# A change to a kernel

A Trainium2 kernel in raw Bass. Each change is traced through the code before it is run; then its result is given, and at the end why.

## The inputs

The reference program's inputs, by name, type and shape:

~~~text
x: float32 [16, 256, 128]
ctx_1024: float32 [16, 64, 128]
fside_BxSxS2_0: float32 [16, 256, 64]
mask_BxS2_ik0: int32 [16, 64]
mask_1x1xSxS2_ik0: int32 [1, 1, 256, 64]
mask_SxS2_bk1: bool [256, 64]
mask_BxS2_bf0: bool [16, 64]
g_xattn: float32 [4]
g_ffn: float32 [4]
L0_xattn_Wq_w: float32 [128, 128]
L0_xattn_Wq_b: float32 [128]
L0_xattn_Wk_w: float32 [128, 128]
L0_xattn_Wk_b: float32 [128]
L0_xattn_Wv_w: float32 [128, 128]
L0_xattn_Wv_b: float32 [128]
L0_xattn_Wo_w: float32 [128, 128]
L0_xattn_Wo_b: float32 [128]
L0_ffn_gate_w: float32 [8, 128]
L0_ffn_W1: float32 [8, 128, 512]
L0_ffn_b1: float32 [8, 512]
L0_ffn_W2: float32 [8, 512, 128]
L0_ffn_b2: float32 [8, 128]
L0_ffn_sW1: float32 [128, 512]
L0_ffn_sb1: float32 [512]
L0_ffn_sW2: float32 [512, 128]
L0_ffn_sb2: float32 [128]
L1_xattn_w_q: float32 [128, 128]
L1_xattn_b_q: float32 [128]
L1_xattn_w_k: float32 [128, 128]
L1_xattn_b_k: float32 [128]
L1_xattn_w_v: float32 [128, 128]
L1_xattn_b_v: float32 [128]
L1_xattn_w_o: float32 [128, 128]
L1_xattn_b_o: float32 [128]
L1_ffn_weight: float32 [128, 128]
L2_xattn_Wq: float32 [128, 128]
L2_xattn_bq: float32 [128]
L2_xattn_Wk: float32 [128, 128]
L2_xattn_bk: float32 [128]
L2_xattn_Wv: float32 [128, 128]
L2_xattn_bv: float32 [128]
L2_xattn_Wo: float32 [128, 128]
L2_xattn_bo: float32 [128]
L2_ffn_w_gate: float32 [128, 16]
L2_ffn_w_noise: float32 [128, 16]
L2_ffn_W1: float32 [16, 128, 256]
L2_ffn_b1: float32 [16, 256]
L2_ffn_W2: float32 [16, 256, 128]
L2_ffn_b2: float32 [16, 128]
L3_xattn_Wq: float32 [128, 128]
L3_xattn_bq: float32 [128]
L3_xattn_Wk: float32 [128, 128]
L3_xattn_bk: float32 [128]
L3_xattn_Wv: float32 [128, 128]
L3_xattn_bv: float32 [128]
L3_xattn_Wo: float32 [128, 128]
L3_xattn_bo: float32 [128]
L3_ffn_switch_w: float32 [128, 8]
L3_ffn_switch_b: float32 [8]
L3_ffn_w1: float32 [8, 128, 512]
L3_ffn_b1: float32 [8, 512]
L3_ffn_w2: float32 [8, 512, 128]
L3_ffn_b2: float32 [8, 128]
~~~

## The kernel

This version passes the check below. Parts that the changes do not touch are left out, as marked.

~~~python
from contextlib import ExitStack
import numpy as np
import concourse.bass as bass
from concourse import mybir
ALU = mybir.AluOpType
ACT = mybir.ActivationFunctionType
AXX = mybir.AxisListType.X
AXXY = mybir.AxisListType.XY
F32 = mybir.dt.float32
I32 = mybir.dt.int32
U32 = mybir.dt.uint32
U8 = mybir.dt.uint8
P = 128
B, S, SK, D = 16, 256, 64, 128
NH, DK = 16, 8
NT = B * S // P
# ... lines 17 to 19 left out
QT = S // P
GH = 4
NG = NH // GH
NP = NH // 2
LAYERS = 4
E0, F0 = 8, 512
CHOICES = (2, 1)
# ... lines 27 to 41 left out
NB = (LAYERS - 1) * B
NU = NB * QT
NV = 2 * DK + 2
VW = B * NP * NV
NS = 6
RT3 = 5 * HT * E0 + 2 * (HT // 2 + HT) * E0
AHEAD = 2
FIRST, FINAL = -4, NB + 6
# ... lines 50 to 54 left out
class Stage:
    def __init__(self, std=None, xn=None, xt=None, xnT=None, xs=None, kept=None, xa=None, ctx=None, kraw=None, vraw=None, kv=None, qp=None, qT=None, kblk=None, vblk=None, scores=None, mx=None, sub=None,
                 t=None, pT=None, o=None, attnT=None, y=None, x=None, esc=None, esum=None, erec=None, prob=None,
# ... lines 58 to 60 left out
        self.scores, self.mx, self.sub, self.t, self.pT, self.o = scores, mx, sub, t, pT, o
# ... lines 62 to 68 left out
ATT_STEPS = dict(kraw=B, vraw=B, kv=B, qp=B, qT=B, kblk=B, vblk=B, scores=B, mx=NT, sub=NT, esc=NT, esum=NT, erec=NT, prob=NT,
                 t=2 * NT, pT=2 * NT, o=NT, attnT=NT, y=NT, x=NT)
FFN_NAMES = "up act y x dup dact dy copied xgt xgT ye ix"
def build(nc, ins, out, sorted_x, sorted_y, sorted_z, token_y):
    ctx = ExitStack()
    with ctx:
# ... lines 75 to 82 left out
        ctxz = sb("ctxz", [P, (2 * B + 1) * SK])
        ident = sb("ident", [P, P])
        hmask = sb("hmask", [P, GH, SK])
# ... lines 86 to 90 left out
        bkm = sb("bkm", [P, LAYERS - 1, GH])
# ... lines 92 to 98 left out
        bias1 = sb("bias1", [P, B, QT, SK])
        bias2 = sb("bias2", [P, QT, SK])
        bias3 = sb("bias3", [P, B, QT, SK])
        mk1 = bias3[:, 0:B // 2].rearrange("p b t k -> p (b t k)").bitcast(I32).rearrange("p (b k) -> p b k", b=B)
        mk2 = sb("mk2", [P, QT, SK], I32)
        mk3 = sb("mk3", [P, QT, SK], U8)
        kp3 = sb("kp3", [P, B, SK], U8)
        pen3 = sb("pen3", [P, QT, SK])
# ... lines 107 to 127 left out
        kblk = sb("kblk", [P, 2, GH, SK])
# ... lines 129 to 131 left out
        pT = sb("pT", [P, 2, NP, P])
# ... lines 133 to 146 left out
        hs = pT[:, 0].rearrange("p a q -> p (a q)").rearrange("p (s f n) -> p s f n", s=2, f=F0 // P)
        yb = pT[:, 1].rearrange("p a q -> p (a q)").rearrange("p (s n) -> p s n", s=2)
        pen1, pkp = (xrows[:, k * NT // 4:(k + 1) * NT // 4, :].rearrange("p t d -> p (t d)").rearrange("p (b k) -> p b k", b=B) for k in range(2))
# ... lines 150 to 152 left out
        pTf = pT[:].rearrange("p s a q -> p (s a q)")
# ... lines 154 to 181 left out
        yslots = [late[:, k * CT:(k + 1) * CT] for k in range(3)] + [pT[:, 1].rearrange("p a q -> p (a q)")[:, k * CT:(k + 1) * CT] for k in range(2)]
# ... lines 183 to 200 left out
        psV, psB, psY = psO[:, 0, :], psO[:, 1, :], psM[:]
# ... lines 202 to 209 left out
        FF = [Stage(**stages(f"ffn{n}", dict.fromkeys(names.split(), 0), 1)[0])
# ... lines 211 to 219 left out
        s_t, s_pT, s_pv = sem("probs_turned"), sem("probs_turned_kept"), sem("values_weighted")
        s_oT, s_oN, s_rc, s_on = sem("sums_kept"), sem("outputs_turned"), sem("sums_inverted"), sem("outputs_scaled")
        s_ont, s_onT, s_y, s_res = sem("heads_turned"), sem("heads_kept"), sem("projected"), sem("attention_added")
        s_qp, s_qT, s_s, s_kv = sem("queries"), sem("queries_kept"), sem("scores"), sem("keys_values_kept")
# ... lines 224 to 229 left out
        s_full, s_free = sem("shared_bank_filled"), sem("shared_bank_read")
# ... lines 231 to 248 left out
        def tile_of(b, qt):
            return b * QT + qt
# ... lines 251 to 309 left out
        def _(sp_):
# ... lines 311 to 336 left out
                sp_.dma_start(w1[:, e], ins["w10"][e]).then_inc(ld["ffn0"], 16)
                sp_.dma_start(w2[:, e], ins["w20"][e].rearrange("(c p) h -> p c h", p=P)).then_inc(ld["ffn0"], 16)
            sp_.dma_start(mk1, ins["mk1"].partition_broadcast(P)).then_inc(ld["mask"], 16)
            sp_.dma_start(mk2[:], ins["mk2"].rearrange("(t p) k -> p t k", p=P)).then_inc(ld["mask"], 16)
            sp_.dma_start(mk3[:], ins["mk3"].rearrange("(t p) k -> p t k", p=P)).then_inc(ld["mask"], 16)
            sp_.dma_start(kp3[:], ins["kp3"].partition_broadcast(P)).then_inc(ld["mask"], 16)
            sp_.dma_start(bias1[:], ins["bias1"].rearrange("b (t p) k -> p b t k", p=P)).then_inc(ld["mask"], 16)
            sp_.dma_start(token[:], ins["token"]).then_inc(ld["blank"], 16)
            for h in range(2):
                sp_.dma_start(sorted_z[h], ins["blank"]).then_inc(ld["blank"], 16)
            sp_.dma_start(wq4[:], ins["wq4"]).then_inc(ld["ffn1"], 16)
            for e in range(E2):
                sp_.dma_start(w21[:, e], ins["w12"][e]).then_inc(ld["ffn2"], 16)
                sp_.dma_start(w22[:, e], ins["w22"][e].rearrange("(c p) h -> p c h", p=P)).then_inc(ld["ffn2"], 16)
            sp_.dma_start(b21[:], ins["b21"]).then_inc(ld["ffn2"], 16)
            sp_.dma_start(b22[:], ins["b22"].partition_broadcast(P)).then_inc(ld["ffn2"], 16)
            sp_.wait_ge(s_setup, 2)
            with sp_.Fori(0, ROWS // CT) as g:
                sp_.dma_start(sorted_x[bass.ds(g * CT, CT), :].rearrange("(t p) d -> p t d", p=P), zeros.rearrange("p (t d) -> p t d", t=CH)).then_inc(ld["zero"], 16)
# ... lines 356 to 362 stand in the diff
                sp_.dma_start(b2[:, 0:E0], ins["b23"].partition_broadcast(P)).then_inc(ld["ffn3"], 16)
                last_moe_sync(sp_)
            for c0, c1 in ((0, NC // 2), (NC // 2, NC // 2 + 2), (NC // 2 + 2, NC - 1), (NC - 1, NC)):
                sp_.wait_ge(*FF[3].x(c1))
                sp_.dma_start(out[c0 * CT:c1 * CT].rearrange("(t p) d -> p t d", p=P), x[:, c0 * CH:c1 * CH, :]).then_inc(s_out, 16)
            sp_.wait_ge(s_out, 4 * 16)
        def statistics(n, tile, count):
            for t in range(count):
                nc.vector.bn_stats(st[:, bass.ds(tile + t, 1), :], x[:, bass.ds(tile + t, 1), :]).then_inc(s_bn1 if n == 2 else s_stat, 1)
        def ln_vector(dve, n):
            q = LN[n]
            if n == 0:
                for h in range(2):
                    dve.wait_ge(ld[f"x{h}"], 16)
                    statistics(0, h * HT, HT)
            dve.wait_ge(s_stat, (LN_PLACE[n] + 1) * NT)
            even, odd = st[:, :, 0:3], st[:, :, 3:6]
            v, y, a, b_ = (vr[:, k] for k in range(4))
            done = [RN_STEPS * LN_PLACE[n]]
# ... lines 382 to 424 left out
        def units(unit, tail):
            for k in range(NT + tail):
                unit(k, k // QT, k // QT % 2, k % QT, k)
# ... lines 428 to 462 left out
        def known(k, low, high=NT + 2):
            return k is None or low <= k < high
        def att_tensor(pe, l):
# ... lines 466 to 468 left out
            def keys_values(b, s):
                nc.tensor.matmul(psM[:, S:S + SK], wat[:, l, 1, :], ctxz[:, bass.ds(b * 2 * SK + SK, SK)], start=True, stop=True)
                for h in range(2):
                    at = S + SK + h * D // 2
                    mm = nc.tensor.matmul(psM[:, at:at + D // 2], ctxz[:, b * 2 * SK + (1 - h) * SK:b * 2 * SK + (3 - h) * SK],
                                          wat[:, l, 2, h * D // 2:(h + 1) * D // 2], start=True, stop=True)
                mm.then_inc(q.kv.sem, 1)
            def scores(b, s, first):
# ... lines 477 to 480 left out
                for g in range(NG):
                    r = slice(32 * g, 32 * g + 32)
                    for qt in range(QT):
# ... lines 484 to 486 left out
            def transpose_rows(u, j, h, first):
                if not first:
                    pe.wait_ge(*q.pT(2 * u + h))
# ... lines 490 to 493 left out
            def times_values(u, s, qt, h):
                pe.wait_ge(*q.pT(2 * u + h + 1))
                for g in (2 * h, 2 * h + 1):
                    for pp in range(2):
                        a = 2 * g + pp
                        mm = nc.tensor.matmul(psO[32 * g:32 * g + 32, qt, 0:P], vblk[:, s, a, :], pT[:, qt, a, :],
# ... lines 500 to 502 left out
            def unit(u, b, s, qt, k):
                j = 2 * s + qt
                last_s = s if qt else 1 - s
                if turned_at(k - 1) is not None:
# ... lines 507 to 510 left out
                if qt == 0 and known(k, 0, NT - 2 * QT):
# ... lines 512 to 524 left out
                if turned_at(k) is not None:
                    pe.wait_ge(*q.pT(min(2 * u + 2, 2 * NT)))
# ... lines 527 to 530 left out
                if k == NT - 2 * QT:
                    pe.wait_ge(*q.vraw(B))
                    pe.wait_ge(*q.qT(B))
                if k >= NT - 2 * QT:
                    router_logits(pe, k - (NT - 2 * QT))
                if qt == 0 and known(k, 0, NT - 2 * QT):
# ... lines 537 to 558 left out
            for k in range(NT + 2):
                unit(k, k // QT, k // QT % 2, k % QT, k)
        def att_scalar(act, l):
# ... lines 562 to 574 left out
            def evac_rows(u, qt, h):
                act.wait_ge(*q.t(2 * u + h + 1))
                nc.scalar.activation(pT[:, qt, 4 * h:4 * h + 4, :].rearrange("p a q -> p (a q)"), psT[:, :], ACT.Copy).then_inc(q.pT.sem, 1)
# ... lines 578 to 580 left out
            def unit(u, b, s, qt, k):
                evac_rows(u, qt, 0)
                if qt == 0 and known(k, 0, NT - 2 * QT):
# ... lines 584 to 588 left out
                if turned_at(k) is not None:
# ... lines 590 to 625 left out
        def att_vector(dve, l, norm_chunk):
            q = AT[l]
            def score_rows(u, b, j, first, early):
# ... lines 629 to 631 left out
                nc.vector.tensor_reduce(mx[:, j, :], src.rearrange("p g (h k) -> p k g h", h=GH), AXXY, ALU.max).then_inc(q.mx.sem, 1)
# ... lines 633 to 635 left out
                for e in range(2):
                    op = nc.vector.tensor_tensor(sp[:, j, e * S * 2:(e + 1) * S * 2].rearrange("p (k g h) -> p k g h", g=NG // 2, h=GH),
                                                 src[:, 2 * e:2 * e + 2].rearrange("p g (h k) -> p k g h", h=GH),
                                                 mx[:, j, :].rearrange("p (k a c) -> p k a c", a=1, c=1).broadcast_to([P, SK, NG // 2, GH]),
# ... lines 640 to 687 left out
        def att_gpsimd(pool, l):
            q = AT[l]
            def keys(b, s, early):
# ... lines 691 to 693 left out
                nc.gpsimd.tensor_tensor(kblk[:, s, :, :], kraw[:, s, :].rearrange("p (a k) -> p a k", a=1).broadcast_to([P, GH, SK]),
# ... lines 695 to 710 left out
            def unit(u, b, s, qt, k):
                j = 2 * s + qt
                if qt == 0 and known(k, 0, NT - 2 * QT):
                    keys(b + 2, s, False)
                if qt == 1 and known(k, 0, NT - QT):
# ... lines 716 to 720 left out
                if spread_at(k) is not None:
                    spread_chunk(pool, spread_at(k))
            for b in range(2):
                keys(b, b, True)
# ... lines 725 to 874 left out
        def route_parts(dve, h):
# ... lines 876 to 888 left out
            def choose():
                dve.wait_ge(s_free, turn["logits", 2 * NC + (h + 1) * (NC // 2) - 1] + 1)
# ... lines 891 to 896 left out
            def rank():
# ... lines 898 to 900 left out
                dve.wait_ge(s_full, turn["rank", h] + 1)
# ... lines 902 to 905 left out
                nc.vector.tensor_tensor(cnt, ps[:, 0], upto[:, src, hh - 1:hh + HT - 1], ALU.add).then_inc(s_free, 1)
# ... lines 907 to 910 left out
            def place_rows():
# ... lines 912 to 915 left out
                dve.wait_ge(s_free, turn["rank", h] + 1)
# ... lines 917 to 1050 left out
        def moe_scalar(act, r, keep_last=None):
# ... lines 1052 to 1066 left out
            for g in range(GROUPS[r]):
                for t in range(group_size(r, g)):
                    j = first_tile(r, g) + t
                    gelu(j)
                    if r == 0 and KEYS_TILE < j <= KEYS_TILE + GH:
# ... lines 1072 to 1100 left out
        def moe_vector(dve, r, take_last=None, choose_second=None, rank_second=None, place_second=None, second_gates=None):
# ... lines 1102 to 1114 left out
                nc.vector.tensor_copy(wcopy[:, j % 4, 1], w2[:, bass.ds(e, 1), :, :].rearrange("p a f n -> p (a f) n")).then_inc(q.copied.sem, 1)
            def output_of_one(g, t):
                n = group_size(1, g)
                dve.wait_ge(*q.y(first_tile(1, g) + t + 1))
                if t == 0:
                    dve.wait_ge(*q.copied(first_tile(1, g) + n))
                    dve.wait_ge(s_ys[g % YS], scattered(g % YS, g))
                nc.vector.tensor_tensor(yslots[g % YS][:, t * P:(t + 1) * P], moe_out[1][:, (first_tile(1, g) + t) % 2, t * P:(t + 1) * P], b2copy[:, g % 2, t, :], ALU.add).then_inc(q.ye.sem, 1)
            def outputs(g):
                s, n = g % 2, group_size(r, g)
                dve.wait_ge(*q.y(first_tile(r, g) + n))
                dve.wait_ge(*q.copied(first_tile(r, g) + n))
                if r:
                    if g >= YS:
                        dve.wait_ge(s_ys[g % YS], scattered(g % YS, g))
                    nc.vector.tensor_tensor(yslots[g % YS][:, 0:n * P], moe_out[r][:, s, 0:n * P], b2copy[:, s, 0:n].rearrange("p t d -> p (t d)"), ALU.add).then_inc(q.ye.sem, 1)
                    return
                if g > 1:
                    dve.wait_ge(s_st[r][s], g // 2 * 16)
                nc.vector.tensor_tensor(yb[:, s, 0:n * P], moe_out[r][:, s, 0:n * P], b2copy[:, s, 0:n].rearrange("p t d -> p (t d)"), ALU.add).then_inc(q.ye.sem, 1)
# ... lines 1135 to 1141 stand in the diff
            ahead = 4 if r else 3
            for j in range(ahead):
                copy_weights(j)
            if r:
                take_last()
                choose_second()
            n = GROUPS[r]
            m = n - (1 if r == 0 else 0) - NC // 2
            for g in range(n):
                if m <= g < m + NC // 2:
                    if r == 0 and g == m:
                        gates_vector(dve)
                    if r:
                        combine_last(dve, 0, g - m)
                    else:
                        combine(dve, 0, 0, g - m)
                if r and g >= SINGLE:
                    for t in range(group_size(r, g)):
                        for j in range(ahead, min(first_tile(r, g) + t + 4, TOTAL[r])):
# ... lines 1161 to 1176 left out
        def penalties(pool):
# ... lines 1178 to 1183 left out
            for qt in range(QT):
                nc.gpsimd.tensor_tensor(bias1[:, :, qt, :], bias1[:, :, qt, :], pen1, ALU.add).then_inc(s_pen, 1)
                nc.gpsimd.tensor_tensor(bias3[:, :, qt, :], pkp, pen3[:, qt, :].rearrange("p (a k) -> p a k", a=1).broadcast_to([P, B, SK]),
                                        ALU.add).then_inc(s_pen, 1)
            pool.wait_ge(s_pen, 8)
        def fetch(pool, r, c, part):
            nch = CHOICES[r]
            nt, s, k = CH * nch, c % 2, c // 2
            if k and part[0] == 0:
                pool.wait_ge(s_ga[r][s], k * nt * 16)
            if r == 0 and c >= NC // 2 and part[0] == 0:
                pool.wait_ge(*FF[0].x(NC + c - NC // 2 + 1))
            at = c * nt % NT
            for m in part:
                nc.gpsimd.indirect_dma_start(fetched[:, at + m, :], None, sorted_y[0:SHARED * CT if c < NC // 2 else TOTAL[0] * P], bass.IndirectOffsetOnAxis(rows[:, c * nt + m:c * nt + m + 1], 0)).then_inc(s_ga[r][s], 16)
# ... lines 1199 to 1203 left out
        def moe_gpsimd(pool, r):
# ... lines 1205 to 1215 left out
            for t in range(NT):
                for m in range(CHOICES[0]):
                    at = t * CHOICES[0] + m
                    nc.gpsimd.indirect_dma_start(sorted_x, bass.IndirectOffsetOnAxis(rows[:, at:at + 1], 0), xrows[:, t, :], None).then_inc(s_sc[0][t // HT], 16)
# ... lines 1220 to 1260 left out
        def setup_tensor(pe):
            pe.wait_ge(s_tw, 1)
            for l in range(1, LAYERS):
                at = psM[:, l * D:(l + 1) * D]
                nc.tensor.matmul(at, bvc[:, l - 1:l].broadcast_to([P, P]), wat[:, l, 3, :], start=True, stop=False)
                nc.tensor.matmul(at, ones1[:, :], bo[:, l, :], start=False, stop=True)
            nc.tensor.matmul(psM[:, 0:1], mmean[:, :], wab[:, 0:1], start=True, stop=True).then_inc(s_ws, 1)
        def setup_vector(dve):
# ... lines 1269 to 1275 left out
            at = 2 * (LAYERS - 1) + 1
            nc.vector.tensor_scalar(gc2[:, :], tg[:, LAYERS + 2:LAYERS + 3].broadcast_to([P, E2]), low * top, None, ALU.mult).then_inc(s_four, 1)
            dve.wait_ge(s_four, at + 1)
            nc.vector.tensor_scalar(gc2[:, 1:2], tg[:, LAYERS + 2:LAYERS + 3], top, None, ALU.mult).then_inc(s_four, 1)
            dve.wait_ge(s_four, at + 2)
# ... lines 1281 to 1283 left out
            for e in range(1, E2):
                dve.wait_ge(s_four, at + 2 + E2 + e)
                nc.vector.scalar_tensor_tensor(b2c[:], b22[:, e, :], gc2[:, e:e + 1], b2c[:], ALU.mult, ALU.add).then_inc(s_four, 1)
        FOUR_SET = 2 * (LAYERS - 1) + 1 + 2 + 1 + E2 + E2 - 1
        def layer(n):
            return 1 + n // B
        def query_norm(n):
            return (n + 4) // 2 if n % 2 == 0 and 0 <= (n + 4) // 2 < NB // 2 else None
        def ffn_norm(n):
            return (n - 4) // 2 if n % 2 == 0 and 0 <= (n - 4) // 2 < 3 * B // 2 else None
        def keys_at(n):
            return {-3: (1, 0), 0: (1, 1), 2: (2, 0), 4: (2, 1), 14: (3, 0), 16: (3, 1)}.get(n)
# ... lines 1296 to 1298 left out
        def combine_at(n):
            return n - 2 if 0 <= n - 2 < NC else None
# ... lines 1301 to 1304 left out
        def ternary_at(n):
            return (n - 7) // 2 if n % 2 and 0 <= (n - 7) // 2 < B // 2 else None
# ... lines 1307 to 1311 left out
        CLOSING, OWN_SHIFT = 2 * NC + NC // 2 - 1, NU - 2
        def quick(c):
            return c is not None and c > 2 * NC + 1
        def behind(c):
            return quick(c) and c != CLOSING
        def logits_at(n):
# ... lines 1318 to 1323 left out
            return c if c < 3 * NC and behind(c) else None
        def normalise_ffn(n):
            return ffn_norm(n) if quick(ffn_norm(n)) else None if quick(ffn_norm(n - 1)) else ffn_norm(n - 1)
        def turn_ffn(n):
            return ffn_norm(n - 1) if quick(ffn_norm(n - 1)) else None if quick(ffn_norm(n - 2)) else ffn_norm(n - 2)
        def scatter_at(n):
            return {NB - 2: range(0, 12), NB: range(12, 16)}.get(n)
        RANK_AT = NB - 4
        RANK_TILE, PLACE_TILE = 4, 7
        KEYS_TILE, FIRST_TILE, ROWS_TILE = 58, 67, 69
        turn = {("keys", 1, 0): 0, ("query", 0): 1}
        normed = {("query", 0): 0}
        for n in range(FIRST, FINAL):
            if logits_at(n) is not None and not quick(logits_at(n)):
                turn["logits", logits_at(n)] = len(turn)
            for kind, c in (("query", query_norm(n - 1)), ("ffn", turn_ffn(n))):
                if c is not None and not (kind == "ffn" and behind(c)) and (kind, c) != ("query", 0):
                    normed[kind, c] = len(normed)
                    turn[kind, c] = len(turn)
            if keys_at(n) and keys_at(n) != (1, 0):
                turn[("keys",) + keys_at(n)] = len(turn)
            if values_at(n):
                turn[("values",) + values_at(n)] = len(turn)
            if quick(logits_at(n)):
                turn["logits", logits_at(n)] = len(turn)
            if behind(turn_ffn(n)):
                normed["ffn", turn_ffn(n)] = len(normed)
                turn["ffn", turn_ffn(n)] = len(turn)
            if ternary_at(n) is not None:
                turn["ternary", ternary_at(n)] = len(turn)
            if down_at(n) is not None:
                turn["down", down_at(n)] = len(turn)
            if combine_at(n) is not None:
                turn["fetched", combine_at(n)] = len(turn)
            if n == RANK_AT:
                turn["rank", 0] = len(turn)
        turn["rank", 1] = len(turn)
        def precomputed(kind, c):
            return kind == "query" and c < NC // 2
        inverse = {}
        for n in range(FIRST, FINAL):
            count = len(set(inverse.values()))
            for kind, c in (("query", query_norm(n)), ("ffn", ffn_norm(n))):
                if c is not None and not precomputed(kind, c):
                    inverse[kind, c] = count
        def inverted(n):
            chunks = sorted(c % NC for c in (query_norm(n), ffn_norm(n)) if c is not None)
            return slice(chunks[0], chunks[-1] + 1, max(chunks[-1] - chunks[0], 1)), len(chunks)
        place = {}
        for n in range(FIRST, FINAL):
            both = [(kind, c) for kind, c in (("query", query_norm(n)), ("ffn", ffn_norm(n))) if c is not None]
            for use in both:
                place[use] = sorted(c % NC for _, c in both).index(use[1] % NC)
        def vals(l, b, p):
            at = (b * NP + p) * NV
            return valsZ[l][:, at:at + 32]
        def keysof(l):
            return keysZ[l].rearrange("p (b j k) -> p b j k", b=B, j=GH)
        def normed_rows(use):
            kind, c = use
            if kind == "ffn" and c >= 2 * NC:
# ... lines 1385 to 1388 left out
        def early_keys_tensor(pe):
            pe.wait_ge(s_four, FOUR_SET)
            nc.tensor.matmul(psY, wat[:, 1, 1, :], ctx3[:, 1:1 + B:2, :], start=True, stop=True).then_inc(s_full, 1)
        def early_keys_scalar(act, j):
            if j == 0:
                act.wait_ge(s_full, turn["keys", 1, 0] + 1)
            op = nc.scalar.activation(keysof(1)[:, 0:8, j, :], psY.rearrange("p (b k) -> p b k", b=8), ACT.Identity, bias=bkm[:, 0, j:j + 1], scale=hmask[:, j, 0:1])
            if j == GH - 1:
                op.then_inc(s_free, 1)
        def early_norm_scalar(act, tiles):
            if tiles[0] == 0:
                act.wait_ge(s_first, 1)
            for t in tiles:
                op = nc.scalar.activation(normed_rows(("query", 0))[:, t, :], x[:, t, :], ACT.Identity, bias=lnb0[:, 0, t:t + 1], scale=lnr0[:, 0, t:t + 1])
            if tiles[-1] == CH - 1:
                op.then_inc(s_xn, 1)
        def early_rows_tensor(pe):
            pe.wait_ge(s_xn, 1)
            pe.wait_ge(s_free, turn["query", 0])
            for t in range(CH):
                mm = nc.tensor.transpose(psY[:, t * P:(t + 1) * P], normed_rows(("query", 0))[:, t, :], ident[:])
            mm.then_inc(s_full, 1)
        def early_rows_scalar(act):
            act.wait_ge(s_full, turn["query", 0] + 1)
            nc.scalar.activation(xq[0], psY, ACT.Copy).then_inc(s_free, 1)
        def stream_tensor(pe):
            def take_bank(use):
                if turn[use]:
                    pe.wait_ge(s_free, turn[use])
            def keys(l, h):
                take_bank(("keys", l, h))
                nc.tensor.matmul(psB, wat[:, l, 1, :], ctx3[:, 1 + h * B:1 + (h + 1) * B:2, :], start=True, stop=True).then_inc(s_full, 1)
            def values(l, g):
# ... lines 1422 to 1424 left out
                mm.then_inc(s_full, 1)
            def norm_rows(use):
                pe.wait_ge(s_xn, normed[use] + 1)
                take_bank(use)
                for t in range(CH):
                    mm = nc.tensor.transpose(psB[:, t * P:(t + 1) * P], normed_rows(use)[:, t, :], ident[:])
                mm.then_inc(s_full, 1)
            def logits(c):
                pe.wait_ge(s_free, turn["ffn", c] + 1)
# ... lines 1434 to 1436 left out
                mm.then_inc(s_full, 1)
            def ranks(h):
# ... lines 1439 to 1442 left out
                nc.tensor.matmul(psB[:, HT * E0:2 * HT * E0], onesm[:, :], oh, start=True, stop=True).then_inc(s_full, 1)
            def queries(n):
                pe.wait_ge(s_free, turn["query", n // 2] + 1)
                if n > AHEAD + 2:
                    pe.wait_ge(s_res, n - AHEAD - 2)
                nc.tensor.matmul(psY[:, 0:S], wat[:, layer(n), 0, :], xq[n // 2 % 2][:, n % 2 * S:n % 2 * S + S], start=True, stop=True).then_inc(s_qp, 1)
            def scores(n):
                pe.wait_ge(s_qT, n + 1)
                pe.wait_ge(s_free, turn["keys", layer(n), n % B // 8] + 1)
                if n:
                    pe.wait_ge(s_add, 2 * n)
                if up_at(n - AHEAD) is not None:
                    pe.wait_ge(s_relu, 4 * (up_at(n - AHEAD) + 1))
                kb = keysof(layer(n))
                for qt in range(QT):
                    for g in range(NG):
                        r = slice(32 * g, 32 * g + 32)
                        mm = nc.tensor.matmul(psS[:, g, qt * 256:qt * 256 + 256], qTs[r, n % 2, qt * P:(qt + 1) * P],
                                              kb[r, n % B].rearrange("p j k -> p (j k)"), start=True, stop=True)
                mm.then_inc(s_s, 1)
            def turn_probs(u, h):
                if h == 0:
                    pe.wait_ge(s_shift, u + 1)
                if u or h:
                    pe.wait_ge(s_pT, 2 * u + h)
                for i in range(4):
# ... lines 1469 to 1487 stand in the diff
                pe.wait_ge(s_oT, n + 1)
                for k in range(4):
                    mm = nc.tensor.transpose(psV[:, k * P:(k + 1) * P], oTs[:, k * P:(k + 1) * P], ident[:])
# ... lines 1491 to 1505 stand in the diff
            def ternary(c):
                pe.wait_ge(s_free, turn["ffn", c] + 1)
                take_bank(("ternary", c))
                for t in range(CH):
                    mm = nc.tensor.matmul(psB[:, t * P:(t + 1) * P], xf[c % 2][:, t * P:(t + 1) * P], wq4[:], start=True, stop=True)
                mm.then_inc(s_full, 1)
            def four_up(i, n):
                c = B // 2 + i // 2
                pe.wait_ge(s_free, turn["ffn", c] + 1)
                pe.wait_ge(s_add, min(2 * (n + AHEAD), NU))
                if i:
                    pe.wait_ge(s_relu, 4 * i)
                for k in range(4):
                    e, f = 2 * (i % 2) + k // 2, k % 2
                    nc.tensor.matmul(psS[:, k, :], w21[:, e, f * P:(f + 1) * P], xf[c % 2], start=True, stop=True).then_inc(s_up, 1)
            def four_down(i):
                pe.wait_ge(s_relu, 4 * i + 4)
                take_bank(("down", i))
                for t in range(CH):
                    for k in range(4):
                        e, f = 2 * (i % 2) + k // 2, k % 2
                        mm = nc.tensor.matmul(psB[:, t * P:(t + 1) * P], fourT[:, i % 2, k, t * P:(t + 1) * P], w22[:, e, f, :], start=(k == 0), stop=(k == 3))
                mm.then_inc(s_full, 1)
            for n in range(FIRST, NB + 3):
                if n == 1 - AHEAD:
# ... lines 1531 to 1552 stand in the diff
                    turn_probs(2 * n + 1, 0)
                if keys_at(n) and keys_at(n) != (1, 0):
                    keys(*keys_at(n))
                if values_at(n):
                    values(*values_at(n))
                if quick(logits_at(n)):
                    logits(logits_at(n))
                if behind(turn_ffn(n)):
                    norm_rows(("ffn", turn_ffn(n)))
                if ternary_at(n) is not None:
                    ternary(ternary_at(n))
                if down_at(n) is not None:
                    four_down(down_at(n))
                if n == RANK_AT:
                    ranks(0)
                if 0 <= n < NB:
# ... lines 1569 to 1576 stand in the diff
                norm_rows(("ffn", 3 * NC - 1))
            def logits_of_last(pe):
                logits(3 * NC - 1)
            def ranks_of_second(pe):
# ... lines 1581 to 1592 stand in the diff
                for e in range(2):
                    op = nc.scalar.activation(at[:, :, :, e * DK:(e + 1) * DK], psB.rearrange("p (b e a d) -> p e b a d", b=4, e=2, d=DK)[:, e],
                                              ACT.Copy, scale=sel[:, e:e + 1])
                op.then_inc(s_free, 1)
# ... lines 1597 to 1603 stand in the diff
                nc.scalar.activation(pT[:, u % 2, 4 * h:4 * h + 4, :].rearrange("p a q -> p (a q)"), psT[:, :], ACT.Exp).then_inc(s_pT, 1)
            def keep_queries(n):
                act.wait_ge(s_qp, n + 1)
                if n > 1:
# ... lines 1608 to 1614 stand in the diff
            def keep_heads(n):
                act.wait_ge(s_ont, n + 1)
                if n:
                    act.wait_ge(s_y, n)
                nc.scalar.activation(onT, psY[:, S:2 * S], ACT.Copy).then_inc(s_onT, 1)
            def keep_normed(use):
                act.wait_ge(s_full, turn[use] + 1)
                nc.scalar.activation((xq if use[0] == "query" else xf)[use[1] % 2], psB, ACT.Copy).then_inc(s_free, 1)
            def normalise(use):
                c, m, k = use[1] % NC, normed[use], place[use]
                if m > 1:
                    act.wait_ge(s_full, turn[[v for v in normed if normed[v] == m - 2][0]] + 1)
                to = normed_rows(use)
                if precomputed(*use):
                    act.wait_ge(s_first, 1)
                    scale, bias = lnr0[:, c], lnb0[:, c]
                else:
                    act.wait_ge(s_rstd, inverse[use] + 1)
                    scale, bias = lnr[:, k], lnb[:, k]
                for t in range(CH):
                    op = nc.scalar.activation(to[:, t, :], x[:, c * CH + t, :], ACT.Identity, bias=bias[:, t:t + 1], scale=scale[:, t:t + 1])
                op.then_inc(s_xn, 1)
            def scale_fetched(k):
                use, cc, first = turn["fetched", k], k // 2, NT // 2 + 2 * k
                act.wait_ge(s_free, use)
                act.wait_ge(s_ga[0][cc % 2], (NC // 4 + cc // 2 + 1) * CHOICES[0] * CH * 16)
                for i in range(CHOICES[0]):
                    for t in (first, first + 1):
                        at = i * S + (t - first) * P
                        op = nc.scalar.activation(psB[:, at:at + P], fetched[:, (t - NT // 2) * CHOICES[0] + i, :], ACT.Copy, scale=pw[:, i, t:t + 1])
                op.then_inc(s_full, 1)
            def four_relu(i, k):
                act.wait_ge(s_up, 4 * i + k + 1)
                if k == 0 and i > 1:
                    act.wait_ge(s_full, turn["down", i - 2] + 1)
                e, f = 2 * (i % 2) + k // 2, k % 2
                nc.scalar.activation(fourT[:, i % 2, k, :], psS[:, k, :], ACT.Relu, bias=b21[:, e, f:f + 1]).then_inc(s_relu, 1)
            act.wait_ge(s_four, FOUR_SET)
# ... lines 1653 to 1687 stand in the diff
                    normalise(("ffn", normalise_ffn(n)))
                if n == NB + 2:
                    gates_scalar(act, 0)
            def keep_last(act):
                keep_normed(("ffn", 3 * NC - 1))
            return keep_last
        def stream_vector(dve):
            def add_bias(u):
                n, qt = divmod(u, QT)
                l, b = layer(n), n % B
                dve.wait_ge(s_s, n + 1)
                if u >= NS:
                    dve.wait_ge(s_t, 2 * (u - NS) + 2)
                bias = bias2[:, qt, :] if l == 2 else (bias1 if l == 1 else bias3)[:, b, qt, :]
                nc.vector.tensor_tensor(ring[:, u % NS, :].rearrange("p (g h k) -> p g h k", g=NG, h=GH),
                                        psS[:, :, qt * 256:(qt + 1) * 256].rearrange("p g (h k) -> p g h k", h=GH),
                                        bias.rearrange("p k -> p () () k").broadcast_to([P, NG, GH, SK]), ALU.add).then_inc(s_add, 1)
            def row_max(u):
                dve.wait_ge(s_add, u + 1)
# ... lines 1707 to 1714 left out
            def scale_outputs(n):
                dve.wait_ge(s_oN, n + 1)
                groups = psV.rearrange("p (a c) -> p a c", c=32)
# ... lines 1718 to 1723 left out
            def add_attention(n):
                l, b = layer(n), n % B
                dve.wait_ge(s_y, n + 1)
                dve.wait_ge(s_bx, n // 2 + 1)
                xt = x[:, QT * b:QT * b + QT, :].rearrange("p a d -> p (a d)")
                nc.vector.scalar_tensor_tensor(xt, psY[:, 0:S], tg[:, l:l + 1], xt, ALU.mult, ALU.add).then_inc(s_res, 1)
                dve.wait_ge(s_res, n + 1)
                for t in range(QT * b, QT * b + QT):
                    nc.vector.bn_stats(st[:, t, :], x[:, t, :]).then_inc(s_bnf, 1)
            def take_logits(c):
                use, t = turn["logits", c], c % (NC // 2) * CH
                dve.wait_ge(s_full, use + 1)
                nc.vector.tensor_tensor(rt3[(c - 2 * NC) // (NC // 2)][:, 0, t:t + CH, :], psB[:, 0:CH * E0].rearrange("p (t e) -> p t e", e=E0),
                                        swb[:, :].rearrange("p e -> p () e").broadcast_to([P, CH, E0]), ALU.add).then_inc(s_free, 1)
            def combine_part(k):
                use, first = turn["fetched", k], NT // 2 + 2 * k
                xt = x[:, first:first + 2, :].rearrange("p a d -> p (a d)")
                dve.wait_ge(s_full, use + 1)
                nc.vector.tensor_tensor(xt, psB[:, 0:S], xt, ALU.add).then_inc(s_part, 1)
                dve.wait_ge(s_part, k + 1)
                nc.vector.tensor_tensor(xt, psB[:, S:2 * S], xt, ALU.add).then_inc(s_free, 1)
                dve.wait_ge(s_free, use + 1)
# ... lines 1746 to 1750 left out
            def add_ternary(c):
                use = turn["ternary", c]
                dve.wait_ge(s_full, use + 1)
                xt = x[:, CH * c:CH * c + CH, :].rearrange("p a d -> p (a d)")
                nc.vector.scalar_tensor_tensor(xt, psB, tg[:, LAYERS + 1:LAYERS + 2], xt, ALU.mult, ALU.add).then_inc(s_free, 1)
                dve.wait_ge(s_free, use + 1)
                query_stats(c)
            def add_four(i):
                use, c = turn["down", i], i // 2
                dve.wait_ge(s_full, use + 1)
                dve.wait_ge(s_b2, c + 1)
                xt = x[:, CH * c:CH * c + CH, :].rearrange("p a d -> p (a d)")
                nc.vector.tensor_tensor(xt, psB, xt, ALU.add).then_inc(s_free, 1)
                if i % 2:
                    dve.wait_ge(s_free, use + 1)
                    query_stats(c)
            dve.wait_ge(*FF[0].ye(GROUPS[0]))
            for keep in (valsA, valsB):
                nc.vector.memset(keep[:, VW:VW + 32 - NV], 0.0)
                nc.vector.tensor_copy(keep[:, 0:VW].rearrange("p (a c) -> p a c", c=NV)[:, :, 2 * DK:NV],
                                      sel[:, :].rearrange("p e -> p () e").broadcast_to([P, B * NP, 2])).then_inc(s_one, 1)
            dve.wait_ge(s_pen, 8)
            choose, rank, place_rows, gates = route_parts(dve, 0)
            for n in range(FIRST, NB + 4):
                if 0 <= 2 * (n + AHEAD) - 2 < NU:
                    add_bias(2 * (n + AHEAD) - 2)
                    add_bias(2 * (n + AHEAD) - 1)
                    if 2 * (n + AHEAD) - 2 >= OWN_SHIFT:
                        scale_outputs(n - 1)
                    row_max(2 * (n + AHEAD) - 2)
                    if 2 * (n + AHEAD) - 2 >= OWN_SHIFT:
                        own_shift(2 * (n + AHEAD) - 2)
                if 0 <= 2 * (n + AHEAD) - 1 < NU:
                    row_max(2 * (n + AHEAD) - 1)
                    if 2 * (n + AHEAD) - 1 >= OWN_SHIFT:
                        own_shift(2 * (n + AHEAD) - 1)
                if logits_at(n) is not None and not quick(logits_at(n)):
                    take_logits(logits_at(n))
                if 0 <= n - 1 < NB and 2 * (n + AHEAD) - 2 != OWN_SHIFT:
                    scale_outputs(n - 1)
                if ternary_at(n) is not None:
                    add_ternary(ternary_at(n))
                if down_at(n) is not None:
# ... lines 1794 to 1796 left out
                if 0 <= n - 2 < NB:
                    add_attention(n - 2)
                if combine_at(n) is not None:
                    combine_part(combine_at(n))
# ... lines 1801 to 1810 left out
                if n == NB + 3:
# ... lines 1812 to 1815 left out
        def stream_gpsimd(pool):
# ... lines 1817 to 1834 left out
            for n in range(FIRST, FINAL):
                cq, cf = query_norm(n), ffn_norm(n)
                lastq, lastf = query_norm(n - 1), ffn_norm(n - 2)
                if cq is not None:
                    pool.wait_ge(*((s_bn1, CH * (cq + 1)) if cq < NC else (s_bnq, CH * (cq - NC + 1))))
                if cf is not None:
                    pool.wait_ge(s_bnf, CH * (cf + 1))
                if cq is not None and cq >= NC // 2 or cf is not None:
                    spread(n, ("query", cq) if cq is not None else ("ffn", cf))
                if 0 <= 2 * (n + AHEAD) - 2 < OWN_SHIFT:
                    shift(2 * (n + AHEAD) - 2)
                if lastf is not None and NC <= lastf < 2 * NC:
                    add_row(("ffn", lastf), b2c[:], s_b2)
                if lastq is not None:
                    add_row(("query", lastq), bx[:, layer(2 * lastq) - 1, :], s_bx)
                if 0 <= 2 * (n + AHEAD) - 1 < OWN_SHIFT:
                    shift(2 * (n + AHEAD) - 1)
                if n == 1 - AHEAD:
# ... lines 1853 to 1856 left out
                if scatter_at(n) is not None:
# ... lines 1858 to 1919 left out
def kernel(**inputs):
# ... lines 1921 to 1929 left out
    spaced = np.zeros((P, 2 * B + 1, SK), np.float32)
    spaced[:, 1::2] = T(a["ctx_1024"].reshape(B * SK, D)).reshape(P, B, SK)
    spaced = spaced.reshape(P, -1)
    head = np.arange(P) // DK % GH
    blank = np.zeros((ROWS3, ZW), np.float32)
    blank[:, D] = (HT * P + np.arange(ROWS3)).astype(np.int32).view(np.float32)
    data = {
        "x": a["x"].reshape(B * S, D),
        "ctxz": spaced,
        "ident": np.eye(P, dtype=np.float32),
        "hmask": np.repeat((head[:, None] == np.arange(GH)).astype(np.float32)[:, :, None] / np.float32(np.sqrt(DK)), SK, 2).astype(np.float32),
# ... lines 1941 to 1975 left out
    out = nc.dram_tensor("out_dram", (B * S, D), F32, kind="ExternalOutput").ap()
    sorted_x, sorted_y = (nc.dram_tensor(name, (rows, D), F32, kind="Internal").ap() for name, rows in (("sorted_x", ROWS), ("sorted_y", TOTAL[0] * P)))
    sorted_z = [nc.dram_tensor(f"sorted_z{half}", (ROWS3, ZW), F32, kind="Internal").ap() for half in range(2)]
    token_y = [nc.dram_tensor(f"token_y{half}", (HT * P + ROWS3, D), F32, kind="Internal").ap() for half in range(2)]
    build(nc, ins, out, sorted_x, sorted_y, sorted_z, token_y)
    r = run_bass_kernel_spmd(nc, [{k + "_dram": v for k, v in data.items()}], core_ids=[0])
    return r.results[0]["out_dram"].reshape(B, S, D)
~~~

## The check

Each version is built for the chip and then run in the instruction-level simulator with its race detector on. The run must end, and the outputs must be finite and agree with the reference within bounds. A version can fail by a data race, a semaphore race, a deadlock, NaN or inf, wrong values, a read of memory that it has not written, or a refusal by the build. The simulator fills memory that was never written with NaN and refuses most reads of bytes that still belong to an earlier tile.

## Change 1, to the kernel above

~~~diff
--- before.py
+++ after.py
@@ -356,7 +356,7 @@
             if LAST > 1:
                 moe_sync(sp_)
             if LAST > 7:
-                sp_.wait_ge(s_pv, 2 * B * QT)
+                sp_.wait_ge(s_pv, 2 * B)
                 for e in range(E0):
                     sp_.dma_start(w1[:, e], ins["w13"][e]).then_inc(ld["ffn3"], 16)
                     sp_.dma_start(w2[:, e], ins["w23"][e].rearrange("(c p) h -> p c h", p=P)).then_inc(ld["ffn3"], 16)
@@ -1135,7 +1135,7 @@
             if r:
                 dve.wait_ge(ld["ffn3"], (2 * E0 + 1) * 16)
                 dve.wait_ge(s_t, 2 * NU)
-                dve.wait_ge(s_pv, NU)
+                dve.wait_ge(s_pv, NB)
             else:
                 dve.wait_ge(*q.x(NC))
                 dve.wait_ge(ld["ffn0"], (2 * (E0 + 1) + 1) * 16)
@@ -1469,19 +1469,18 @@
                     p = 4 * h + i
                     mm = nc.tensor.transpose(psT[:, i * P:(i + 1) * P], ring[:, u % NS, p * P:(p + 1) * P], ident[:])
                 mm.then_inc(s_t, 1)
-            def weigh_values(u):
-                n, qt = divmod(u, QT)
-                pe.wait_ge(s_pT, 2 * u + 2)
+            def weigh_values(n):
+                pe.wait_ge(s_pT, 4 * n + 4)
                 pe.wait_ge(s_free, turn["values", layer(n), n % B // 4] + 1)
-                if u == 0:
+                if n == 0:
                     pe.wait_ge(s_one, 2)
-                if qt == 0 and n:
+                else:
                     pe.wait_ge(s_on, n)
+                sums = psV.rearrange("p (t h q) -> p t h q", t=QT, h=2)
                 for half in range(2):
                     for r in range(4):
                         p = 4 * half + r
-                        at = (QT * qt + half) * P
-                        mm = nc.tensor.matmul(psV[32 * r:32 * r + 32, at:at + P], vals(layer(n), n % B, p), pT[:, qt, p, :],
+                        mm = nc.tensor.matmul(sums[32 * r:32 * r + 32, :, half, :], vals(layer(n), n % B, p), pT[:, :, p, :],
                                               start=True, stop=True, tile_position=(0, 32 * r))
                 mm.then_inc(s_pv, 1)
             def turn_outputs(n):
@@ -1491,15 +1490,15 @@
                 mm.then_inc(s_oN, 1)
             def turn_heads(n):
                 pe.wait_ge(s_on, n + 1)
-                if n + 2 + AHEAD < NB:
-                    pe.wait_ge(s_qT, n + AHEAD + 3)
-                else:
-                    pe.wait_ge(s_res, n)
                 for qt in range(QT):
                     mm = nc.tensor.transpose(psY[:, S + qt * P:S + (qt + 1) * P], on[:, qt * P:(qt + 1) * P], ident[:])
                 mm.then_inc(s_ont, 1)
             def project(n):
                 pe.wait_ge(s_onT, n + 1)
+                if n + 2 + AHEAD < NB:
+                    pe.wait_ge(s_qT, n + AHEAD + 3)
+                else:
+                    pe.wait_ge(s_res, n)
                 for qt in range(QT):
                     mm = nc.tensor.matmul(psY[:, qt * P:(qt + 1) * P], onT[:, qt * P:(qt + 1) * P], wat[:, layer(n), 3, :], start=True, stop=True)
                 mm.then_inc(s_y, 1)
@@ -1531,22 +1530,22 @@
                     pe.wait_ge(*FF[0].ye(GROUPS[0]))
                 if logits_at(n) is not None and not quick(logits_at(n)):
                     logits(logits_at(n))
+                if 0 <= n - 1 < NB:
+                    weigh_values(n - 1)
                 if 0 <= n < NB:
                     turn_probs(2 * n, 0)
                 if 0 <= n + AHEAD < NB:
                     queries(n + AHEAD)
-                if 0 <= 2 * n - 1 < NU:
-                    weigh_values(2 * n - 1)
+                if query_norm(n - 1):
+                    norm_rows(("query", query_norm(n - 1)))
+                if turn_ffn(n) is not None and not behind(turn_ffn(n)):
+                    norm_rows(("ffn", turn_ffn(n)))
                 if 0 <= n < NB:
                     turn_probs(2 * n, 1)
                 if 0 <= n - 2 < NB:
                     turn_heads(n - 2)
                 if 0 <= n - 1 < NB:
                     turn_outputs(n - 1)
-                if query_norm(n - 1):
-                    norm_rows(("query", query_norm(n - 1)))
-                if turn_ffn(n) is not None and not behind(turn_ffn(n)):
-                    norm_rows(("ffn", turn_ffn(n)))
                 if up_at(n) is not None:
                     four_up(up_at(n), n)
                 if 0 <= n < NB:
@@ -1569,8 +1568,6 @@
                     turn_probs(2 * n + 1, 1)
                 if 0 <= n - 2 < NB:
                     project(n - 2)
-                if 0 <= 2 * n < NU:
-                    weigh_values(2 * n)
                 if 0 <= n + AHEAD < NB:
                     scores(n + AHEAD)
             def norm_of_last(pe):
@@ -1581,12 +1578,14 @@
                 ranks(1)
             return norm_of_last, logits_of_last, ranks_of_second
         def stream_scalar(act):
-            def keep_keys(l, h):
-                act.wait_ge(s_full, turn["keys", l, h] + 1)
-                for j in range(GH):
+            def keep_keys(l, h, part):
+                if part[0] == 0:
+                    act.wait_ge(s_full, turn["keys", l, h] + 1)
+                for j in part:
                     op = nc.scalar.activation(keysof(l)[:, h * 8:h * 8 + 8, j, :], psB.rearrange("p (b k) -> p b k", b=8), ACT.Identity,
                                               bias=bkm[:, l - 1, j:j + 1], scale=hmask[:, j, 0:1])
-                op.then_inc(s_free, 1)
+                if part[-1] == GH - 1:
+                    op.then_inc(s_free, 1)
             def keep_values(l, g):
                 act.wait_ge(s_full, turn["values", l, g] + 1)
                 at = valsZ[l][:, 0:VW].rearrange("p (b a c) -> p b a c", b=B, c=NV)[:, g * 4:(g + 1) * 4]
@@ -1597,7 +1596,7 @@
             def keep_probs(u, h):
                 act.wait_ge(s_t, 2 * u + h + 1)
                 if h == 0 and u > 1:
-                    act.wait_ge(s_pv, u - 1)
+                    act.wait_ge(s_pv, u // QT)
                 if h == 0 and u == 1:
                     for s in range(2):
                         act.wait_ge(s_st[0][s], GROUPS[0] // 2 * 16)
@@ -1608,7 +1607,7 @@
                     act.wait_ge(s_s, n - 1)
                 nc.scalar.activation(qTs[:, n % 2, :], psY[:, 0:S], ACT.Identity, bias=bqk[:, layer(n), 0:1]).then_inc(s_qT, 1)
             def keep_outputs(n):
-                act.wait_ge(s_pv, 2 * n + 2)
+                act.wait_ge(s_pv, n + 1)
                 if n:
                     act.wait_ge(s_oN, n)
                 nc.scalar.activation(oTs[:], psV, ACT.Copy).then_inc(s_oT, 1)
@@ -1653,35 +1652,37 @@
             for n in range(FIRST, NB + 3):
                 if 0 <= n < NB:
                     keep_probs(2 * n, 0)
-                if 0 <= n + AHEAD < NB:
-                    keep_queries(n + AHEAD)
                 if 0 <= n - 1 < NB:
                     keep_outputs(n - 1)
                 if 0 <= n < NB:
                     keep_probs(2 * n, 1)
-                if 0 <= n - 2 < NB:
-                    keep_heads(n - 2)
                 if query_norm(n - 1):
                     keep_normed(("query", query_norm(n - 1)))
                 if turn_ffn(n) is not None and not behind(turn_ffn(n)):
                     keep_normed(("ffn", turn_ffn(n)))
                 if 0 <= n < NB:
                     keep_probs(2 * n + 1, 0)
+                if 0 <= n + AHEAD < NB:
+                    keep_queries(n + AHEAD)
+                if 0 <= n - 2 < NB:
+                    keep_heads(n - 2)
                 if behind(turn_ffn(n)):
                     keep_normed(("ffn", turn_ffn(n)))
                 if up_at(n) is not None:
                     for k in range(4):
                         four_relu(up_at(n), k)
                 if keys_at(n) and keys_at(n) != (1, 0):
-                    keep_keys(*keys_at(n))
+                    keep_keys(*keys_at(n), range(GH // 2))
                 if values_at(n):
                     keep_values(*values_at(n))
+                if 0 <= n < NB:
+                    keep_probs(2 * n + 1, 1)
+                if keys_at(n) and keys_at(n) != (1, 0):
+                    keep_keys(*keys_at(n), range(GH // 2, GH))
+                if combine_at(n) is not None:
+                    scale_fetched(combine_at(n))
                 if normalise_ffn(n) is not None and not quick(normalise_ffn(n)):
                     normalise(("ffn", normalise_ffn(n)))
-                if combine_at(n) is not None:
-                    scale_fetched(combine_at(n))
-                if 0 <= n < NB:
-                    keep_probs(2 * n + 1, 1)
                 if query_norm(n):
                     normalise(("query", query_norm(n)))
                 if quick(normalise_ffn(n)):
~~~

### Trace

1. The diff, in order.
 - SP: wait on `s_pv` goes from `2 * B * QT` to `2 * B` before the w1/w2 reload.
 - `moe_vector`: `s_pv` from NU to NB.
 - `weigh_values` is now per batch: one increment, moving operand `pT[:, :, p, :]`, output in psV through a `sums` view.
 - `turn_heads` loses its waits on `s_qT`/`s_res`, and `project` gains them (bank psY).
 - Tensor loop: `weigh_values(n - 1)` moves to the head, and `norm_rows` moves before `turn_probs(2n, 1)`.
 - `keep_keys` is split in two parts. `keep_probs` and `keep_outputs` get new `s_pv` counts.
 - Scalar loop: `keep_queries` and `keep_heads` move after `keep_probs(2n+1, 0)`, `keep_keys` part 2 and `scale_fetched` go after `keep_probs(2n+1, 1)`.

2. Constants: QT=2, NB=48, NU=96, NT=32, AHEAD=2, OWN_SHIFT=94. A 512-column chunk is CH=4 tiles, so NC=8.

3. Are the `s_pv` counts right? The old SP count was 64 units, which is 32 batches = 2*B. NU=96 units are 48 batches = NB. `keep_probs(u, 0)` overwrites `pT[:, u % 2]`: u=2 waits for 1 (batch 0), u=3 for 1, u=50 for 25, u=95 for 47. Each covers the previous batch's read of both slots. `keep_outputs(n)` waits n+1. These counts hold.

4. Is the new matmul the same arithmetic? Old column start: (2*qt+half)*128. `sums` has t stride 256 and h stride 128, hence the same columns. Moving is [128, 2, 128], 256 columns, output 32 x 2 x 128 in one bank. Each of the eight uses start=True with k=1 product, so nothing accumulates and cleared bits do no harm. The two halves write disjoint columns. Legal and equal.

5. Does `weigh_values(n-1)` in iteration n block? Iteration 1: `s_pT` 4 comes from `keep_probs(1, 1)` in ACT's iteration 0, `s_one` 2 from the prologue. Iteration 20: `s_pT` 80 from ACT iteration 19, `s_on` 19 from `scale_outputs(18)` in DVE iteration 19, fed by `turn_outputs(18)` in PE iteration 19. Iteration 48 runs batch 47 and the loop reaches 50. No cycle.

6. Does the `norm_rows` move block? It waits for `s_xn` from the end of ACT's previous iteration and for `s_free` of earlier users of psB. `turn` lists query and ffn before keys in an iteration, and the loop keeps that order. `keep_normed` stands after `keep_probs(2n, 1)`, whose `turn_probs` waits only on `keep_probs(2n, 0)`. Closed.

7. Does splitting `keep_keys` make a cycle? `s_free` now rises after `keep_probs(2n+1, 1)`, so PE must not take psB between `keys` and `turn_probs(2n+1, 1)` in the same iteration. Keys come at n = 0, 2, 4, 14, 16. `ternary_at` needs odd n from 7, and quick logits and ranks are late. `values_at` and `down_at` are among the lines left out, so those two stay undecided. `scale_fetched` comes after part 2 on ACT, so it is clear.

8. psY, middle trip, n=20. PE runs `queries(22)` into psY[0:256], then `turn_heads(18)` into psY[256:512], now without `s_qT`. ACT reads psY[0:256] in `keep_queries(22)`. Can they overlap in the bank? The Trainium skill's PSUM page says that two engines in one bank and quadrant collide even at disjoint columns. ACT first passes `keep_probs(41, 0)`, which waits `s_t` 83 from `turn_probs(41, 0)`, issued by PE after `turn_heads(18)`. By the TensorE page, matmuls complete in program order, so the heads are written before `keep_queries` starts. `project(18)` then waits `s_qT` 23 = `keep_queries(22)`. Ordered.

9. DVE on the same bank, n=20: `add_attention(17)` reads psY[0:256]. `queries(22)` waits `s_res` 22-4=18, which is `add_attention(17)`. `turn_heads(18)` follows it on PE. Ordered by the queries.

10. Last trips: queries stop when n+2 reaches 48, so iteration 46 has none. The old `turn_heads(44)` took the else branch, `pe.wait_ge(s_res, n)` with 44, meaning `add_attention(43)` done. That wait is now in `project`, after the transposes. What else orders `turn_heads(44)` behind `add_attention(43)`?
 - Its own wait: `s_on` 45, from `scale_outputs(44)` in DVE iteration 45. The printed vector loop puts that before `add_attention(43)` in the same iteration.
 - `weigh_values(45)`: `s_on` 45 and `s_pT` 184, from ACT iteration 45.
 - `turn_probs(92, 0)`: `s_shift` 93. The pool does shift(92) in its iteration 45, after row_max(92), early in DVE iteration 45. The pool's `s_bnf` wait that would imply `add_attention(43)` (CH*22=88) is in pool iteration 46, after this shift.
 - `scores(47)`: `s_add` 94, from the head of DVE iteration 45.
 - `norm_rows` in iteration 46: query_norm(45) is None, turn_ffn(46) is None because ffn_norm(44)=20 is quick.
 - ACT before `keep_probs(92, 0)`: normalise_ffn(45) is None, and the one of iteration 44 needs only chunk 20, through `add_attention(41)`.
 None reaches `add_attention(43)`.

11. The pair: `project(43)` fills psY[0:256] and raises `s_y` 44. DVE may read it in `scalar_tensor_tensor(xt, psY[:, 0:S], ...)` while PE writes psY[256:512] in `turn_heads(44)`. Same bank, all four quadrants, different engines, no semaphore between. The bytes are disjoint, so values alone would be right in a byte-wise view, but the bank is shared. On a normal schedule several PE and ACT steps lie between, so overlap depends on how late DVE is.

12. The next trips repeat it: `turn_heads(45)` waits `s_on` 46, from `scale_outputs(45)`, which stands before `add_attention(44)` in DVE iteration 46. own_shift(94) is there too, also before it. Batches 46 and 47 are the same against `add_attention(45)` and `(46)`.

13. Weighing: counts, shapes and data flow hold, and a deadlock would need a coincidence in unseen schedule lines. The one fault shown by printed lines is the unordered PE write and DVE read of bank psY for heads 44 to 47, left open when the `s_res` wait moved to `project`. The forecast is a PSUM bank conflict reported as a data race. The doubt is whether the detector judges disjoint columns by missing order or only by actual overlap.

Verdict before the run: it fails with a data race (chance of passing: 27 in 100).

### Result

The version deadlocked.

~~~text
DeadlockException: Deadlock detected!
simulate(): machine quiescent with 37 timeline(s) still parked — deadlock:
  core 0 I-14378: parked on SemWait { wait: SyncWait { sync_type: semaphore, id: 178, ant_name: Some("outputs_turned"), wait_mode: sem_ge_imm, wait_value: Some(43), wait_reg: None }, receive_overhead_ns: 7 }
  core 0 I-17728: parked on SemWait { wait: SyncWait { sync_type: semaphore, id: 193, ant_name: Some("stats_for_ffn"), wait_mode: sem_ge_imm, wait_value: Some(84), wait_reg: None }, receive_overhead_ns: 8 }
  core 0 I-250: parked on SemWait { wait: SyncWait { sync_type: semaphore, id: 219, ant_name: Some("scatter1_0"), wait_mode: sem_ge_imm, wait_value: Some(256), wait_reg: None }, receive_overhead_ns: 0 }
  core 0 I-6046: parked on SemWait { wait: SyncWait { sync_type: semaphore, id: 204, ant_name: Some("shared_bank_read"), wait_mode: sem_ge_imm, wait_value: Some(96), wait_reg: None }, receive_overhead_ns: 29 }
[cut]
~~~

## Trying a fix

The cut message parks `outputs_turned` at 43, `stats_for_ffn` at 84 (pool trip 44, chunk 20) and `shared_bank_read` at 96. Only trip 43 turns two chunks before `turn_probs(86, 1)`: query 23 and ffn 19, which is CLOSING and so not `behind`. The 96 is likely the ffn turn, counted partly through left-out functions. `norm_rows(("ffn", 19))` needs `keep_normed(("query", 23))`. On ACT that follows `keep_probs(86, 1)`, which needs `turn_probs(86, 1)`, issued later by PE. The moved ffn `norm_rows` closed this cycle. It must follow `turn_probs(2 * n, 1)`; query can stay early, and ACT's order stays. Steps 10 to 12 also show `turn_heads` lacking its `s_res` order from batch 44, so that wait returns there.

~~~diff
--- before.py
+++ after.py
@@ -1491,4 +1491,6 @@
             def turn_heads(n):
                 pe.wait_ge(s_on, n + 1)
+                if n + 2 + AHEAD >= NB:
+                    pe.wait_ge(s_res, n)
                 for qt in range(QT):
                     mm = nc.tensor.transpose(psY[:, S + qt * P:S + (qt + 1) * P], on[:, qt * P:(qt + 1) * P], ident[:])
@@ -1539,8 +1541,8 @@
                 if query_norm(n - 1):
                     norm_rows(("query", query_norm(n - 1)))
+                if 0 <= n < NB:
+                    turn_probs(2 * n, 1)
                 if turn_ffn(n) is not None and not behind(turn_ffn(n)):
                     norm_rows(("ffn", turn_ffn(n)))
-                if 0 <= n < NB:
-                    turn_probs(2 * n, 1)
                 if 0 <= n - 2 < NB:
                     turn_heads(n - 2)
~~~

In trip 43 PE now issues `turn_probs(86, 1)` before it waits for the query rows, so ACT reaches both `keep_normed` calls. The order of turns on psB is unchanged. The added wait for 44 needs `add_attention(43)` in vector trip 45, whose inputs come from PE trip 45, so it adds no cycle, and the later three are alike. The remaining risk is a fault in the last trips or in the second expert phase, which the deadlock hid. Chance of passing: 85 in 100.

The patched version passed the check.

The run confirms that the deadlock is gone; the patched version was not run on a chip. In the patched trip 43 PE still waits on `s_xn` for query 23 before `turn_probs(86, 1)`; what it now waits for afterwards is the `keep_normed` that frees psB. The ffn hunk cures the deadlock but orders more than needed: it also gives up the early `norm_rows` for chunks 0 to 17, though of the chunks that this call turns only chunk 19 shares a trip with a query. By the printed order, moving the query's `keep_normed` ahead of `keep_probs(2 * n, 1)` would also serve (not run). No run tested the `s_res` hunk alone; `project` keeps the same wait, now redundant.

## Why change 1 failed

The deciding rule comes from the code: a queue cannot pass its own blocked wait. Before the change both `norm_rows` calls stood after `turn_probs(2 * n, 1)`, so ScalarE's producer was already issued when PE waited for psB. The hangs page of the Trainium skill names unsatisfiable semaphore waits as a cause of hangs, so a chip would hang too (not run).

The trace in hindsight. Step 6 went wrong. It closed on "whose `turn_probs` waits only on `keep_probs(2n, 0)`", looking at the wait inside `turn_probs` but not at the two `norm_rows` now queued in front of it. It also checked that `turn` order was kept, without asking who frees psB between query and ffn. Step 7 asked this very question, but only for `keys`. Step 13 then wrote a deadlock off as needing unseen lines, and called the psY order the one fault that printed lines show; the printed lines show this cycle as well.

The counts in steps 3, 4 and 8 hold on recount. Steps 10 to 12 describe a missing order for heads 44 onwards, first reached in iteration 46, after the hang. No run shows it, and some stream lines that could order it are left out. The patched version does not have it, since `pe.wait_ge(s_res, n)` is back in `turn_heads` for those heads.

To carry over. When a call that waits for a shared bank moves ahead of work that another engine waits for, go through every iteration, special cases such as `CLOSING` included, and check that no reader that must free the bank for that call waits, directly or through its own queue, for work queued behind the call.
